# A change to a kernel

A Trainium2 kernel in Tile for eight cores. Each change is traced through the code before it is run; then its result is given, and at the end why.

## The inputs

From the reference program:

~~~python
kernel_name = 'mk_cond_seq_d1_seqx_r4_7206e9'
~~~

The reference program's inputs, by name, type and shape, before any split over the cores:

~~~text
x: bfloat16 [16, 256, 256]
cond_1024: bfloat16 [16, 256]
L0_cond_W_ada: bfloat16 [256, 256]
L0_cond_b_ada: bfloat16 [256]
L0_cond_ln1_g: bfloat16 [256]
L0_cond_ln1_b: bfloat16 [256]
L0_cond_Wqkv: bfloat16 [3072, 256]
L0_cond_qn_g: bfloat16 [64]
L0_cond_qn_b: bfloat16 [64]
L0_cond_kn_g: bfloat16 [64]
L0_cond_kn_b: bfloat16 [64]
L0_cond_Wout: bfloat16 [256, 1024]
L0_cond_mlp_g: bfloat16 [256]
L0_cond_mlp_b: bfloat16 [256]
L0_cond_Wgate: bfloat16 [8, 256]
L0_cond_fc1s: bfloat16 [8, 1024, 256]
L0_cond_b1s: bfloat16 [8, 1024]
L0_cond_fc2s: bfloat16 [8, 256, 1024]
L0_cond_b2s: bfloat16 [8, 256]
~~~

## The kernel

This version passes the check below.

~~~python
import ml_dtypes
import numpy as np
import concourse.bass as bass
import concourse.tile as tile
from concourse import mybir
from concourse.replica_groups import CoreAddress, get_dma_mask_from_physical, logical_to_physical_core_id
from concourse.kernels.custom_comms.mesh import tile_mesh_allgather_device, tile_mesh_alltoall_device
BF = mybir.dt.bfloat16
F32 = mybir.dt.float32
AF = mybir.ActivationFunctionType
ALU = mybir.AluOpType
AX = mybir.AxisListType
ALL = ("core_a", "core_b", "hbm")
GROUPS = [list(range(8))]
def input_shard_spec():
    return {
        "x": (ALL, None, None),
        "cond_1024": (ALL, None),
        "L0_cond_fc1s": (ALL, None, None),
        "L0_cond_fc2s": (ALL, None, None),
    }
I32 = mybir.dt.int32
C0, DC = -0.45, 0.1
NS = 112
HN = 4 * NS
def _vpos(c):
    def jj(c):
        return c % 4 if c < 8 else (c + 2) % 4
    half = jj(c) // 2
    return jj(c), half, [k for k in range(16) if jj(k) // 2 == half].index(c)
def _consts():
    p = np.arange(128)
    a = {}
    a["ident"] = np.eye(128)
    blk = (p[:, None] // 64) == (p[None, :] // 64)
    a["cblk"] = np.eye(128) - blk / 64.0
    ob = np.zeros((128, 38))
    for o in (6, 14):
        ob[:64, o] = 1 / 64
        ob[64:, o + 1] = 1 / 64
    a["ob"] = ob
    b = {}
    b["tri"] = (p[:, None] < p[None, :]).astype(float)
    b["iota"] = np.tile(p[None, :].astype(float), (128, 1))
    sel = np.zeros((128, 8, 128))
    for c in range(16):
        j, half, idx = _vpos(c)
        for h in range(2):
            for o in (0, 8):
                sel[32 * j + o + 2 * (c // 4) + h, idx, h * 64:(h + 1) * 64] = 1
    f = {}
    f["identf"] = np.eye(128)
    f["cgrid"] = np.tile((C0 + DC * np.arange(16))[None, :], (128, 1))
    f["k32"] = ((p[:, None] % 32) == np.arange(32)[None, :]).astype(float)
    f["mlo"] = -(((p[:, None] % 32) // 8) == 1).astype(float)
    f["tv"] = (p % 32)[:, None] * 32.0 ** -(np.arange(5) + 1.0)[None, :]
    return a, b, {"sel": sel}, f
def _pack(d, dt):
    offs, arrs, o = {}, [], 0
    for k, v in d.items():
        v2 = v.reshape(v.shape[0], -1)
        offs[k] = (o, v.shape)
        o += v2.shape[1]
        arrs.append(v2)
    return np.ascontiguousarray(np.concatenate(arrs, 1).astype(dt)), offs, o
def _ind():
    ind = np.zeros((8, 8, NS))
    for e in range(8):
        ind[e, e] = 1
    return ind.reshape(8, 8 * NS).astype(ml_dtypes.bfloat16)
def kernel(tc, ins, outs):
    nc = tc.nc
    V, S, P, T, G = nc.vector, nc.scalar, nc.gpsimd, nc.tensor, nc.sync
    I = {k.replace("L0_cond_", ""): v for k, v in ins.items()}
    x, cond = I["x"], I["cond_1024"]
    out = outs[0]
    from contextlib import ExitStack
    with ExitStack() as st:
        sb = st.enter_context(tc.tile_pool(name="sb", bufs=1))
        wk = st.enter_context(tc.tile_pool(name="wk", bufs=2))
        s1x = ExitStack()
        s1 = s1x.enter_context(tc.tile_pool(name="s1", bufs=1))
        s0x = ExitStack()
        s0 = s0x.enter_context(tc.tile_pool(name="s0", bufs=1))
        ps = st.enter_context(tc.tile_pool(name="ps", bufs=1, space=bass.MemoryType.PSUM))
        def psA(dt=F32, shape=None, nm="psA"):
            return ps.tile(shape or [128, 1024], dt, name=nm, tag="A", bufs=2)
        def psB(dt=F32, shape=None, nm="psB"):
            return ps.tile(shape or [128, 512], dt, name=nm, tag="B", bufs=3)
        def psC(dt=F32, shape=None, nm="psC"):
            return ps.tile(shape or [128, 512], dt, name=nm, tag="C", bufs=1)
        packs = {}
        loads = []
        cnames = ["ca", "cbb", "csel", "cf"]
        for d, nm in zip(_consts(), cnames):
            f32 = nm == "cf"
            arr, offs, n = _pack(d, np.float32 if f32 else ml_dtypes.bfloat16)
            t = sb.tile([128, n], F32 if f32 else BF, name=nm)
            loads.append((t, nc.inline_tensor(arr, "const_" + nm)))
            for k, (o, sh) in offs.items():
                m = int(np.prod(sh[1:]))
                ap = t[:, o:o + m]
                packs[k] = ap.rearrange("p (a b) -> p a b", a=sh[1]) if len(sh) == 3 else ap
        K = packs
        def cload(eng, i):
            t, src = loads[i]
            eng.dma_start(out=t[0:src.shape[0]], in_=src[:, :])
        vec = s0.tile([32, 256], BF, name="vec")
        V.memset(vec[:], 0.0)
        vec2 = s0.tile([32, 256], BF, name="vec2")
        V.memset(vec2[:], 0.0)
        dum = sb.tile([128, 512], BF, name="dum")
        V.memset(dum[:], 0.0)
        ind = sb.tile([128, 8, NS], BF, name="ind")
        b1s = sb.tile([128, 1024], BF, name="b1s")
        b2s = sb.tile([128, 256], BF, name="b2s")
        x_sb = sb.tile([128, 4, 256], BF, name="x_sb")
        xv = x[:, :, :].rearrange("b (p j) d -> p b (j d)", j=2)
        G.dma_start(out=x_sb[:].rearrange("p (b j) d -> p b (j d)", b=2), in_=xv)
        cload(S, 0)
        cnd = sb.tile([2, 256], BF, name="cnd")
        S.dma_start(out=cnd[:], in_=cond[:, :])
        for i, nm in enumerate(["ln1_g", "ln1_b", "b_ada"]):
            (P if i % 2 else S).dma_start(out=vec[i:i + 1, :], in_=I[nm][:].unsqueeze(0))
        S.preload_act_table(AF.Exp)
        wada = s0.tile([128, 2, 256], BF, name="wada")
        G.dma_start(out=wada[:], in_=I["W_ada"][:, :].rearrange("(c p) d -> p c d", p=128))
        wqkv = s0.tile([128, 24, 256], BF, name="wqkv")
        wv_ = I["Wqkv"][:, :].rearrange("(c p) d -> p c d", p=128)
        for q, c0 in enumerate([0, 8, 4, 12, 16, 20]):
            G.dma_start(out=wqkv[:, c0:c0 + 4, :], in_=wv_[:, c0:c0 + 4, :])
        cload(G, 2)
        cload(G, 3)
        fc1 = s0.tile([128, 8, 256], BF, name="fc1")
        G.dma_start(out=fc1[:], in_=I["fc1s"][0, :, :].rearrange("(c p) d -> p c d", p=128))
        fc2 = s0.tile([128, 2, 1024], BF, name="fc2")
        G.dma_start(out=fc2[:], in_=I["fc2s"][0, :, :].rearrange("(c p) d -> p c d", p=128))
        for i, nm in enumerate(["qn_g", "qn_b", "kn_g"]):
            G.dma_start(out=vec2[2 + i:3 + i, 0:128].rearrange("p (h d) -> p h d", h=2), in_=I[nm][:].unsqueeze(0).unsqueeze(0).to_broadcast([1, 2, 64]))
        for i, nm in enumerate(["mlp_g", "mlp_b"]):
            G.dma_start(out=vec2[i:i + 1, :], in_=I[nm][:].unsqueeze(0))
        wout = s0.tile([128, 2, 1024], BF, name="wout")
        G.dma_start(out=wout[:], in_=I["Wout"][:, :].rearrange("(c p) d -> p c d", p=128))
        wg = sb.tile([8, 256], BF, name="wg")
        G.dma_start(out=wg[:], in_=I["Wgate"][:, :])
        rst = s0.tile([128, 512], BF, name="rst")
        P.memset(ind[:], 0.0)
        P.memset(b1s[:], 0.0)
        P.memset(b2s[:], 0.0)
        cload(G, 1)
        ind_d = nc.inline_tensor(_ind(), "const_ind")
        G.dma_start(out=ind[0:8].rearrange("p e s -> p (e s)"), in_=ind_d[:, :])
        G.dma_start(out=b1s[0:8, :], in_=I["b1s"][:, :])
        G.dma_start(out=b2s[0:8, :], in_=I["b2s"][:, :])
        ident = K["ident"]
        ones = sb.tile([128, 128], BF, name="ones")
        P.memset(ones[:], 1.0)
        onesf = sb.tile([128, 128], F32, name="onesf")
        P.memset(onesf[:], 1.0)
        o512 = sb.tile([128, 128], BF, name="o512")
        P.memset(o512[:], 1.0 / 512)
        iota8 = sb.tile([128, NS, 8], BF, name="iota8")
        P.tensor_copy(iota8[:], K["iota"][:, 0:NS].unsqueeze(2).to_broadcast([128, NS, 8]))
        epsc = sb.tile([128, 1], F32, name="epsc")
        V.memset(epsc[:], 1e-5)
        vsb = s1.tile([128, 4, 16, 65], BF, name="vsb")
        P.memset(vsb[:, :, :, 64:65], 1.0)
        PE_, DVE_, ACT_ = mybir.EngineType.PE, mybir.EngineType.DVE, mybir.EngineType.Activation
        def transp(dst, src):
            k = src.shape[0]
            T.transpose(dst, src, ident[:k, :k])
        def rsqrt_ops(dst, v, n, iters=2):
            w = wk.tile([128, n], F32, name="nr_w", tag="nr_w")
            vh = wk.tile([128, n], F32, name="nr_vh", tag="nr_vh")
            a = wk.tile([128, n], F32, name="nr_a", tag="nr_a")
            y = wk.tile([128, n], I32, name="nr_y", tag="nr_y")
            yf = y[:].bitcast(F32)
            def s_w(): V.tensor_scalar_add(w[:], v, 1e-5)
            def s_y(): V.tensor_scalar(y[:], w[:].bitcast(I32), 1, None, op0=ALU.logical_shift_right)
            def s_vh(): V.tensor_scalar(vh[:], w[:], -0.5, None, op0=ALU.mult)
            def s_y2(): V.tensor_scalar(y[:], y[:], -1.0, float(0x5F3759DF), op0=ALU.mult, op1=ALU.add)
            steps = [s_w, s_y, s_vh, s_y2]
            for it in range(iters):
                def s_1(): V.tensor_mul(a[:], yf, yf)
                def s_2(): V.tensor_mul(a[:], a[:], vh[:])
                def s_3(last=(it == iters - 1)): V.scalar_tensor_tensor(dst if last else yf, in0=a[:], scalar=1.5, in1=yf, op0=ALU.add, op1=ALU.mult)
                steps += [s_1, s_2, s_3]
            return steps
        def rsqrt_nr(dst, v, n):
            for s_ in rsqrt_ops(dst, v, n):
                s_()
        def ln_stats(src, j, stt, mv):
            V.bn_stats(out=stt[:, j, :], in_=src[:, j, :])
            V.bn_aggr(out=mv[:, j, :], in_=stt[:, j, :])
        fm = ExitStack()
        fm.enter_context(tc.manual_schedule(engines={PE_, DVE_, ACT_}))
        vs = psC(F32, [128, 512])
        def warm(n):
            for _ in range(n):
                T.matmul(vs[:], lhsT=dum[:, 0:128], rhs=dum[:], start=True, stop=True)
        warm(7)
        z = s0.tile([128, 4, 256], BF, name="z")
        stt1 = wk.tile([128, 4, 6], F32, name="stt", tag="stt")
        mv1 = wk.tile([128, 4, 2], F32, name="mv", tag="mv")
        rs1 = wk.tile([128, 4], F32, name="rs", tag="rs")
        for j in range(4):
            V.bn_stats(out=stt1[:, j, :], in_=x_sb[:, j, :])
            if j:
                V.bn_aggr(out=mv1[:, j - 1, :], in_=stt1[:, j - 1, :])
        V.bn_aggr(out=mv1[:, 3, :], in_=stt1[:, 3, :])
        nr = rsqrt_ops(rs1[:], mv1[:, :, 1], 4)
        for s_ in nr[:6]:
            s_()
        sps = psB(BF, [128, 2, 2])
        for kk in range(2):
            transp(sps[:, kk, :], cnd[:, kk * 128:(kk + 1) * 128])
        sg = sb.tile([128, 2, 2], F32, name="sg")
        S.activation(sg[:], sps[:], AF.Exp, scale=-1.0)
        V.tensor_scalar_add(sg[:], sg[:], 1.0)
        nr[6]()
        V.reciprocal(sg[:], sg[:])
        nr[7]()
        wps = psB(BF, [128, 2, 256])
        for c in range(2):
            for kk in range(2):
                transp(wps[:, kk, c * 128:(c + 1) * 128], wada[:, c, kk * 128:(kk + 1) * 128])
        wadaT = s0.tile([128, 2, 256], BF, name="wadaT")
        S.copy(wadaT[:], wps[:])
        vps = psB(BF, [128, 2, 32])
        for kk in range(2):
            transp(vps[:, kk, :], vec[:, kk * 128:(kk + 1) * 128])
        vc = sb.tile([128, 2, 32], F32, name="vc")
        slT = sb.tile([128, 2, 2], BF, name="slT")
        V.tensor_mul(slT[:], sg[:], sps[:])
        nr[8]()
        V.tensor_copy(vc[:], vps[:])
        nr[9]()
        bsum = sb.tile([128, 2, 1], F32, name="bsum")
        V.tensor_add(bsum[:], vc[:, :, 1:2], vc[:, :, 2:3])
        wT = s0.tile([128, 2, 3072], BF, name="wT")
        def centre(c0, engs):
            for kk in range(2):
                tp = psB()
                for c in range(4):
                    T.matmul(tp[:, c * 128:(c + 1) * 128], lhsT=wqkv[:, c0 + c, kk * 128:(kk + 1) * 128], rhs=K["cblk"], start=True, stop=True)
                dst = wT[:, kk, c0 * 128:(c0 + 4) * 128]
                engs[kk](dst, tp[:])
        def x_transp(kk):
            tp = psA(BF, [128, 512])
            for j in range(4):
                transp(tp[:, j * 128:(j + 1) * 128], x_sb[:, j, kk * 128:(kk + 1) * 128])
            S.copy(xT[:, kk, :], tp[:])
        xT = sb.tile([128, 2, 512], BF, name="xT")
        x_transp(0)
        x_transp(1)
        shp = psB(F32, [128, 2, 2])
        for c in range(2):
            for kk in range(2):
                T.matmul(shp[:, c, :], lhsT=wadaT[:, kk, c * 128:(c + 1) * 128], rhs=slT[:, kk, :], start=(kk == 0), stop=(kk == 1))
        centre(0, [S.copy, S.copy])
        shift = sb.tile([128, 2, 2], F32, name="shift")
        for j in range(4):
            V.tensor_scalar(z[:, j, :], x_sb[:, j, :], mv1[:, j, 0:1], rs1[:, j:j + 1], op0=ALU.subtract, op1=ALU.mult)
            if j == 0:
                V.tensor_tensor(out=shift[:], in0=shp[:], in1=bsum[:].to_broadcast([128, 2, 2]), op=ALU.add)
        centre(8, [S.copy, S.copy])
        warm(2)
        hT = s0.tile([128, 2, 512], BF, name="hT")
        tps_ = []
        for kk in range(2):
            tp = psA(BF, [128, 512])
            tps_.append(tp)
            for j in range(4):
                transp(tp[:, j * 128:(j + 1) * 128], z[:, j, kk * 128:(kk + 1) * 128])
        for kk in range(2):
            for b in range(2):
                V.tensor_scalar(hT[:, kk, b * 256:(b + 1) * 256], tps_[kk][:, b * 256:(b + 1) * 256], vc[:, kk, 0:1], shift[:, kk, b:b + 1], op0=ALU.mult, op1=ALU.add)
        qkT = s1.tile([128, 16, 512], BF, name="qkT")
        sqs = {}
        def qk(c):
            qp = psB() if order.index(c) % 3 == 2 else psA(F32, [128, 512])
            for kk in range(2):
                T.matmul(qp[:], lhsT=wT[:, kk, c * 128:(c + 1) * 128], rhs=hT[:, kk, :], start=(kk == 0), stop=(kk == 1))
            S.copy(qkT[:, c, :], qp[:])
            sq = s0.tile([128, 512], BF, name="sq", tag="sq", bufs=7)
            V.tensor_mul(sq[:], qkT[:, c, :], qkT[:, c, :])
            sqs[c] = sq
        def varm(c0):
            for c in range(c0, c0 + 4):
                j = _vpos(c)[0]
                g = c // 4
                T.matmul(vs[32 * j:32 * j + 32, :], lhsT=K["ob"][:, 6 - 2 * g:38 - 2 * g], rhs=sqs.pop(c)[:], start=(c0 == 0), stop=(c0 == 12))
        vT = [None, None]
        def v_transp(kk):
            tp = psB(BF, [128, 1024])
            for c in range(8):
                transp(tp[:, c * 128:(c + 1) * 128], wqkv[:, 16 + c, kk * 128:(kk + 1) * 128])
            V.tensor_copy(wT[:, kk, 2048:3072], tp[:])
        gain = sb.tile([128, 1], F32, name="gain")
        bq = sb.tile([128, 1], F32, name="bq")
        vc2 = sb.tile([128, 2, 32], F32, name="vc2")
        order = [c0 + i for c0 in (0, 8, 4, 12) for i in range(4)]
        for i, c in enumerate(order):
            qk(c)
            if i in (5, 9, 13):
                varm([0, 8, 4][(i - 5) // 4])
            if i == 1:
                centre(4, [V.tensor_copy, S.copy])
            if i == 4:
                centre(12, [V.tensor_copy, S.copy])
            if i == 7:
                S.preload_act_table(AF.Ln)
                v_transp(0)
            if i == 10:
                v_transp(1)
            if i == 13:
                vps2 = psB(BF, [128, 2, 32])
                for kk in range(2):
                    transp(vps2[:, kk, :], vec2[:, kk * 128:(kk + 1) * 128])
                V.tensor_copy(vc2[:], vps2[:])
        def v_proj(j, eng):
            vp = psA()
            for nn in range(2):
                for kk in range(2):
                    T.matmul(vp[:, nn * 512:(nn + 1) * 512], lhsT=hT[:, kk, j * 128:(j + 1) * 128], rhs=wT[:, kk, 2048 + nn * 512:2048 + (nn + 1) * 512], start=(kk == 0), stop=(kk == 1))
            eng(vsb[:, j, :, 0:64], vp[:].rearrange("p (h d) -> p h d", h=16))
        fcT = s0.tile([128, 4096], BF, name="fcT")
        f1v = fcT[:, 0:2048].rearrange("p (k h) -> p k h", k=2)
        f2v = fcT[:, 2048:4096].rearrange("p (c d) -> p c d", c=8)
        def fc_transp(i, eng):
            if i < 2:
                tp = psB(BF, [128, 1024])
                for c in range(8):
                    transp(tp[:, c * 128:(c + 1) * 128], fc1[:, c, i * 128:(i + 1) * 128])
                eng(f1v[:, i, :], tp[:])
            else:
                hh = i - 2
                tp = psB(BF, [128, 4, 256])
                for c4 in range(4):
                    for dc in range(2):
                        c = hh * 4 + c4
                        transp(tp[:, c4, dc * 128:(dc + 1) * 128], fc2[:, dc, c * 128:(c + 1) * 128])
                eng(f2v[:, hh * 4:(hh + 1) * 4, :], tp[:])
        v_proj(0, V.tensor_copy)
        varm(12)
        lnv = s0.tile([128, 512], F32, name="lnv")
        rhi = s0.tile([128, 512], BF, name="rhi")
        S.activation(lnv[:], vs[:], AF.Ln, bias=epsc[:])
        for b in range(2):
            S.activation(lnv[:, b * 256:(b + 1) * 256], lnv[:, b * 256:(b + 1) * 256], AF.Exp, scale=-0.5)
        fc_transp(0, V.tensor_copy)
        fc_transp(1, V.tensor_copy)
        v_proj(1, S.copy)
        V.tensor_mul(gain[:], vc2[:, 0, 2:3], vc2[:, 0, 4:5])
        V.tensor_mul(bq[:], vc2[:, 0, 3:4], vc2[:, 0, 4:5])
        for b in range(2):
            bs = slice(b * 256, (b + 1) * 256)
            V.tensor_copy(rhi[:, bs], lnv[:, bs])
            V.scalar_tensor_tensor(rst[:, bs], in0=rhi[:, bs], scalar=K["mlo"], in1=lnv[:, bs], op0=ALU.mult, op1=ALU.add)
        v_proj(2, S.copy)
        oT = sb.tile([128, 8, 512], BF, name="oT")
        recs = sb.tile([128, 16, 4], F32, name="recs")
        wall = sb.tile([128, 8, 4096], BF, name="wall")
        wgT = sb.tile([128, 2, 8], BF, name="wgT")
        woT = sb.tile([128, 8, 264], BF, name="woT")
        def bcast(c, ts=slice(0, 512)):
            _, half, idx = _vpos(c)
            hs = slice(64 * half, 64 * half + 64)
            bc = psB()
            T.matmul(bc[:, ts], lhsT=K["sel"][hs, idx, :], rhs=rst[hs, ts], start=True, stop=True)
            return bc
        def norm(c, bc, ts=slice(0, 512)):
            if c < 8:
                tmp = s0.tile([128, 512], BF, name="qtmp", tag="qtmp", bufs=3)
                V.scalar_tensor_tensor(tmp[:, ts], in0=qkT[:, c, ts], scalar=gain[:], in1=bc[:, ts], op0=ALU.mult, op1=ALU.mult)
                (V if c < 2 else P).tensor_scalar_add(qkT[:, c, ts], tmp[:, ts], bq[:])
            else:
                V.tensor_mul(qkT[:, c, ts], qkT[:, c, ts], bc[:, ts])
        def scores(u):
            pr, b = u // 2, u % 2
            sp = psA()
            spv = sp[:].rearrange("p (h m n) -> p h m n", h=2, m=2)
            for m in range(2):
                for h in range(2):
                    hp = slice(h * 64, (h + 1) * 64)
                    T.matmul(spv[:, h, m, :], lhsT=qkT[hp, 8 + pr, b * 256 + m * 128:b * 256 + (m + 1) * 128], rhs=qkT[hp, pr, b * 256:(b + 1) * 256], start=True, stop=True)
            pt = s0.tile([128, 2, 2, 256], BF, name="pt", tag="pt", bufs=3)
            S.activation(pt[:].rearrange("p h m n -> p (h m n)"), sp[:], AF.Exp, scale=0.125)
            return pt
        def attend(u, pt):
            pr, b = u // 2, u % 2
            op = psB(F32, [128, 2, 2, 65])
            for n in range(2):
                for h in range(2):
                    for m in range(2):
                        T.matmul(op[:, n, h, :], lhsT=pt[:, h, m, n * 128:(n + 1) * 128], rhs=vsb[:, b * 2 + m, pr * 2 + h, :], start=(m == 0), stop=(m == 1))
            rec = recs[:, u, :].rearrange("p (n h o) -> p n h o", n=2, h=2)
            V.reciprocal(rec, op[:, :, :, 64:65])
            ob = s0.tile([128, 2, 2, 64], BF, name="ob", tag="ob", bufs=3)
            V.tensor_tensor(out=ob[:], in0=op[:, :, :, 0:64], in1=rec.to_broadcast([128, 2, 2, 64]), op=ALU.mult)
            return ob
        def back(u, ob):
            pr, b = u // 2, u % 2
            otp = psC(BF, [128, 256])
            for n in range(2):
                transp(otp[:, n * 128:(n + 1) * 128], ob[:, n, :, :].rearrange("p h d -> p (h d)"))
            (S.copy if u < 9 else V.tensor_copy)(oT[:, pr, b * 256:(b + 1) * 256], otp[:])
        def wo_transp(hh):
            tp = psB(BF, [128, 4, 256])
            for c4 in range(4):
                for dc in range(2):
                    c = hh * 4 + c4
                    transp(tp[:, c4, dc * 128:(dc + 1) * 128], wout[:, dc, c * 128:(c + 1) * 128])
            V.tensor_copy(woT[:, hh * 4:(hh + 1) * 4, 0:256], tp[:])
        def wg_transp():
            gp = psB(BF, [128, 2, 8])
            for kk in range(2):
                transp(gp[:, kk, :], wg[:, kk * 128:(kk + 1) * 128])
            V.tensor_copy(wgT[:], gp[:])
        def wo_gate():
            gps = psB(F32, [128, 8, 8])
            for c in range(8):
                for dc in range(2):
                    T.matmul(gps[:, c, :], lhsT=wout[:, dc, c * 128:(c + 1) * 128], rhs=wgT[:, dc, :], start=(dc == 0), stop=(dc == 1))
            V.tensor_copy(woT[:, :, 256:264], gps[:])
        pts, obs = {}, {}
        t0, t1 = slice(0, 256), slice(256, 512)
        bk, bq_ = bcast(8, t0), bcast(0, t0)
        norm(8, bk, t0)
        norm(0, bq_, t0)
        bk, bq_ = bcast(8, t1), bcast(0, t1)
        norm(8, bk, t1)
        norm(0, bq_, t1)
        pts[0] = scores(0)
        fc_transp(2, V.tensor_copy)
        bk = bcast(9)
        pts[1] = scores(1)
        bq_ = bcast(1)
        norm(9, bk)
        norm(1, bq_)
        v_proj(3, S.copy)
        fc_transp(3, V.tensor_copy)
        tile_mesh_allgather_device(tc, wall[:], fcT[:], "R p f -> S p R f", replica_groups=GROUPS, stream="w")
        fill = {2: wg_transp, 4: lambda: wo_transp(0), 7: lambda: wo_transp(1), 10: wo_gate}
        for u in range(16):
            if 0 < u < 15:
                pts[u + 1] = scores(u + 1)
            if u % 2 == 0 and u // 2 + 2 < 8:
                pr2 = u // 2 + 2
                bk, bq_ = bcast(8 + pr2), bcast(pr2)
                norm(8 + pr2, bk)
            obs[u] = attend(u, pts.pop(u))
            if u:
                back(u - 1, obs.pop(u - 1))
            if u % 2 == 0 and u // 2 + 2 < 8:
                norm(pr2, bq_)
            if u in fill:
                fill[u]()
        back(15, obs.pop(15))
        fm.close()
        x2 = sb.tile([128, 4, 256], F32, name="x2")
        stt2 = sb.tile([128, 4, 6], F32, name="stt2")
        mv2 = sb.tile([128, 4, 2], F32, name="mv2")
        prob = sb.tile([128, 8, 4], F32, name="prob")
        pje = prob[:].rearrange("p e j -> p j e")
        s0x.close()
        s1x.close()
        s2 = st.enter_context(tc.tile_pool(name="s2", bufs=1, reuse_waits="tile"))
        every = s2.tile([128, 7, 4, 256], BF, name="every")
        P.memset(every[:], 0.0)
        vals = nc.dram_tensor("gate_vals", [32, 128], F32)
        man = ExitStack()
        man.enter_context(tc.manual_schedule(engines={PE_, DVE_, ACT_}))
        def idle(n):
            dps = psC(F32, [128, 512])
            for _ in range(n):
                T.matmul(dps[:], lhsT=dum[:, 0:128], rhs=dum[:], start=True, stop=True)
        nmx = sb.tile([128, 4], F32, name="nmx")
        ex = sb.tile([128, 4, 8], F32, name="ex")
        sm = sb.tile([128, 4, 1], F32, name="sm")
        for j in range(4):
            yp = psB(F32, [128, 264])
            for c in range(8):
                T.matmul(yp[:], lhsT=oT[:, c, j * 128:(j + 1) * 128], rhs=woT[:, c, :], start=(c == 0), stop=False)
            for kk in range(2):
                T.matmul(yp[:, 256:264], lhsT=xT[:, kk, j * 128:(j + 1) * 128], rhs=wgT[:, kk, :], start=False, stop=(kk == 1))
            V.tensor_reduce(out=nmx[:, j:j + 1], in_=yp[:, 256:264], axis=AX.X, op=ALU.max, negate=True)
            if j < 3:
                V.tensor_add(x2[:, j, :], yp[:, 0:256], x_sb[:, j, :])
            S.activation(ex[:, j, :], yp[:, 256:264], AF.Exp, bias=nmx[:, j:j + 1], accum_out=sm[:, j, :])
            if j < 3:
                ln_stats(x2, j, stt2, mv2)
            else:
                V.tensor_add(x2[:, j, :], yp[:, 0:256], x_sb[:, j, :])
        S.preload_act_table(AF.Gelu_apprx_tanh)
        V.reciprocal(sm[:], sm[:])
        V.tensor_tensor(out=pje, in0=ex[:], in1=sm[:].to_broadcast([128, 4, 8]), op=ALU.mult)
        rs2 = wk.tile([128, 4], F32, name="rs", tag="rs")
        nr = rsqrt_ops(rs2[:], mv2[:, :, 1], 4)
        pq = sb.tile([128, 2, 8, 4], BF, name="pq")
        V.tensor_scalar_add(pq[:, 0], prob[:], -0.125)
        idle(4)
        ptp = psB(F32, [32, 128])
        T.matmul(ptp[:], lhsT=prob[:].rearrange("p e j -> p (e j)"), rhs=K["identf"], start=True, stop=True)
        probT = sb.tile([32, 128], F32, name="probT")
        V.tensor_mul(pq[:, 1], pq[:, 0], pq[:, 0])
        ln_stats(x2, 3, stt2, mv2)
        nr[0]()
        stp = psB(F32, [128, 16])
        for j in range(4):
            T.matmul(stp[:], lhsT=o512[:], rhs=pq[:, :, :, j].rearrange("p t e -> p (t e)"), start=(j == 0), stop=(j == 3))
        idle(7)
        nr[1]()
        nr[2]()
        m2 = sb.tile([128, 8], F32, name="m2")
        S.activation(m2[:], stp[:, 0:8], AF.Square)
        S.copy(probT[:], ptp[:])
        tile_mesh_alltoall_device(tc, vals[:, :], probT[:], "R (S j) f -> S (R j) f", replica_groups=GROUPS, stream="p")
        vbs = s2.tile([128, 1024], F32, name="vbs")
        vsrc = vals[:, :].flatten().rearrange("(g n) -> g n", g=4).unsqueeze(1).to_broadcast([4, 32, 1024])
        G.dma_start(out=vbs[:], in_=vsrc)
        u1 = sb.tile([128, 8, 4], F32, name="u1")
        V.scalar_tensor_tensor(u1[:], in0=prob[:], scalar=-0.125, in1=stp[:, 0:8].unsqueeze(2).to_broadcast([128, 8, 4]), op0=ALU.add, op1=ALU.subtract)
        nr[3]()
        var = sb.tile([128, 8], F32, name="var")
        V.tensor_sub(var[:], stp[:, 8:16], m2[:])
        nr[4]()
        V.tensor_scalar(var[:], var[:], 1e-14, None, op0=ALU.max)
        nr[5]()
        rdi = sb.tile([128, 8, 1], I32, name="rdi")
        V.tensor_scalar(rdi[:, :, 0], var[:].bitcast(I32), 1, None, op0=ALU.logical_shift_right)
        nr[6]()
        V.tensor_scalar(rdi[:, :, 0], rdi[:, :, 0], -1.0, float(0x5F3759DF), op0=ALU.mult, op1=ALU.add)
        nr[7]()
        V.tensor_tensor(out=u1[:], in0=u1[:], in1=rdi[:].bitcast(F32).to_broadcast([128, 8, 4]), op=ALU.mult)
        nr[8]()
        cmpl = s2.tile([128, 8, 16, 4], BF, name="cmpl")
        V.tensor_tensor(out=cmpl[:], in0=u1[:].unsqueeze(2).to_broadcast([128, 8, 16, 4]), in1=K["cgrid"].unsqueeze(1).unsqueeze(3).to_broadcast([128, 8, 16, 4]), op=ALU.is_ge)
        nr[9]()
        cnp = psB(F32, [128, 8, 16])
        for j in range(4):
            T.matmul(cnp[:], lhsT=ones[:], rhs=cmpl[:, :, :, j], start=(j == 0), stop=(j == 3))
        idle(4)
        nmr = sb.tile([128, 4], F32, name="nmr")
        V.scalar_tensor_tensor(nmr[:], in0=mv2[:, :, 0], scalar=-1.0, in1=rs2[:], op0=ALU.mult, op1=ALU.mult)
        nk = sb.tile([128, 8, 16], F32, name="nk")
        V.tensor_scalar(nk[:], cnp[:], NS + 0.5, DC, op0=ALU.is_gt, op1=ALU.mult)
        nn8 = sb.tile([128, 8, 1], F32, name="nn8")
        V.tensor_reduce(out=nn8[:], in_=nk[:], axis=AX.X, op=ALU.add)
        cand = sb.tile([128, 8, 4], BF, name="cand")
        V.scalar_tensor_tensor(cand[:], in0=nn8[:].to_broadcast([128, 8, 4]), scalar=C0, in1=u1[:], op0=ALU.add, op1=ALU.is_le)
        slp = psB(F32, [128, 8, 4])
        T.matmul(slp[:].rearrange("p e j -> p (e j)"), lhsT=K["tri"], rhs=cand[:].rearrange("p e j -> p (e j)"), start=True, stop=False)
        for s in range(1, 4):
            T.matmul(slp[:, :, s:4], lhsT=ones[:], rhs=cand[:, :, 0:4 - s], start=False, stop=(s == 3))
        off = sb.tile([128, 8, 4], F32, name="off")
        V.tensor_scalar(off[:], cand[:], -1000.0, 1000.0, op0=ALU.mult, op1=ALU.add)
        sltb = sb.tile([128, 4, 1, 8], BF, name="sltb")
        V.tensor_tensor(out=sltb[:, :, 0, :].rearrange("p j e -> p e j"), in0=slp[:], in1=off[:], op=ALU.add)
        idle(3)
        zn = s2.tile([128, 4, 256], BF, name="zn")
        for j in range(4):
            S.activation(zn[:, j, :], x2[:, j, :], AF.Identity, scale=rs2[:, j:j + 1], bias=nmr[:, j:j + 1])
        p3 = sb.tile([128, 8, 4, 3], BF, name="p3")
        pr1 = sb.tile([128, 8, 4], F32, name="pr1")
        P.tensor_copy(p3[:, :, :, 0], prob[:])
        P.tensor_sub(pr1[:], prob[:], p3[:, :, :, 0])
        P.tensor_copy(p3[:, :, :, 1], pr1[:])
        P.tensor_sub(p3[:, :, :, 2], pr1[:], p3[:, :, :, 1])
        D = s2.tile([128, 4, NS, 8], BF, name="D")
        gpk = [psA(F32, [128, 2, 512]), psA(F32, [128, 2, 512])]
        De = s2.tile([128, 4, 8, NS], BF, name="De")
        def de_copy(j):
            S.copy(De[:, j], D[:, j].rearrange("p s e -> p e s"))
        def gt_evac(nn):
            V.tensor_scalar(gT[:, 0, nn], gpk[0][:, nn, 0:HN], vc2[:, 0, 0:1], vc2[:, 0, 1:2], op0=ALU.mult, op1=ALU.add)
            S.activation(gT[:, 1, nn], gpk[1][:, nn, 0:HN], AF.Identity, scale=vc2[:, 1, 0:1], bias=vc2[:, 1, 1:2])
        gT = s2.tile([128, 2, 2, HN], BF, name="gT")
        for j in range(4):
            V.tensor_tensor(out=D[:, j], in0=iota8[:], in1=sltb[:, j].to_broadcast([128, NS, 8]), op=ALU.is_equal)
            if j < 3:
                de_copy(j)
        for nn in range(2):
            for j in range(4):
                for kk in range(2):
                    T.matmul(gpk[kk][:, nn, 0:HN], lhsT=zn[:, j, kk * 128:(kk + 1) * 128], rhs=D[:, j, :, nn * 4:(nn + 1) * 4].rearrange("p s e -> p e s"), start=(j == 0), stop=(j == 3))
            gt_evac(nn)
            if nn == 0:
                de_copy(3)
        lo0 = sb.tile([128, 1], F32, name="lo0")
        P.memset(lo0[:], 0.0)
        srch = {"thr": K["tv"][:, 0:1], "lo": lo0}
        def search_a(r):
            cnt = s2.tile([128, 1], F32, name="cnt", tag="cnt", bufs=2)
            junk = s2.tile([128, 1024], BF, name="junk", tag="junk", bufs=2)
            V.tensor_scalar(junk[:], vbs[:], srch["thr"], None, op0=ALU.is_ge, op1=ALU.add, accum_out=cnt[:])
            cx = s2.tile([128, 32], F32, name="cx", tag="cx", bufs=2)
            V.tensor_scalar(cx[:], K["k32"], cnt[:], None, op0=ALU.mult)
            base = s2.tile([128, 1], F32, name="base", tag="base", bufs=2)
            V.tensor_scalar_add(base[:], srch["lo"][:], -(32.0 ** -(r + 1)))
            srch["cx"], srch["base"] = cx, base
        def search_b(r):
            step = 32.0 ** -(r + 1)
            tot = psC(F32, [128, 32])
            T.matmul(tot[:], lhsT=onesf[:], rhs=srch["cx"][:], start=True, stop=True)
            nk_ = s2.tile([128, 32], F32, name="nk_", tag="nk_", bufs=2)
            nx = s2.tile([128, 1], F32, name="nx", tag="nx", bufs=2)
            V.tensor_scalar(nk_[:], tot[:], 511.5, None, op0=ALU.is_ge, op1=ALU.add, accum_out=nx[:])
            lo = s2.tile([128, 1], F32, name="lo", tag="lo", bufs=2)
            V.scalar_tensor_tensor(lo[:], in0=nx[:], scalar=step, in1=srch["base"][:], op0=ALU.mult, op1=ALU.add)
            srch["lo"] = lo
            if r < 4:
                thr = s2.tile([128, 1], F32, name="thr", tag="thr", bufs=2)
                V.tensor_add(thr[:], lo[:], K["tv"][:, r + 1:r + 2])
                srch["thr"] = thr[:]
        psl = psB(F32, [128, 8, 3])
        psv = sb.tile([128, 8], F32, name="psv")
        def slot_probs():
            for e in range(8):
                for j in range(4):
                    T.matmul(psl[0:NS, e, :], lhsT=De[:, j, e, :], rhs=p3[:, e, j, :], start=(j == 0), stop=(j == 3))
        C = s2.tile([128, 8, 512], BF, name="C")
        def c_part(e2):
            tp = psB(BF, [128, 2, 512])
            for ei in range(2):
                for j in range(4):
                    transp(tp[0:NS, ei, j * 128:(j + 1) * 128], De[:, j, e2 * 2 + ei, :])
            return tp
        def c_copy(e2, tp):
            V.tensor_copy(C[0:NS, e2 * 2:e2 * 2 + 2, :], tp[0:NS])
        y1 = s2.tile([128, 8, 2, HN], BF, name="y1")
        f1a = wall[:, :, 0:2048].rearrange("p e (k h) -> p e k h", k=2)
        f2a = wall[:, :, 2048:4096].rearrange("p e (c d) -> p e c d", c=8)
        hps = {}
        def fc1_half(hc, nn):
            if nn == 0:
                hps[hc] = psA(F32, [128, 2, 512])
            hp_ = hps[hc]
            T.matmul(hp_[:, nn, 0:HN], lhsT=b1s[:, hc * 128:(hc + 1) * 128], rhs=ind[:, nn * 4:(nn + 1) * 4, :].rearrange("p e s -> p (e s)"), start=True, stop=False)
            for e4 in range(4):
                e = nn * 4 + e4
                for kk in range(2):
                    T.matmul(hp_[:, nn, e4 * NS:(e4 + 1) * NS], lhsT=f1a[:, e, kk, hc * 128:(hc + 1) * 128], rhs=gT[:, kk, nn, e4 * NS:(e4 + 1) * NS], start=False, stop=(kk == 1 and e4 == 3))
            if nn:
                S.activation(y1[:, hc], hp_[:, :, 0:HN], AF.Gelu_apprx_tanh)
        def fc1_part(hc):
            fc1_half(hc, 0)
            fc1_half(hc, 1)
        search_a(0)
        fc1_part(0)
        slot_probs()
        search_b(0)
        V.tensor_reduce(out=psv[0:NS], in_=psl[0:NS], axis=AX.X, op=ALU.add)
        search_a(1)
        fc1_part(1)
        tp = c_part(0)
        fc1_half(2, 0)
        search_b(1)
        search_a(2)
        c_copy(0, tp)
        fc1_half(2, 1)
        fc1_part(3)
        search_b(2)
        search_a(3)
        fc1_part(4)
        tp = c_part(1)
        fc1_half(5, 0)
        search_b(3)
        search_a(4)
        c_copy(1, tp)
        fc1_half(5, 1)
        fc1_part(6)
        tp = c_part(2)
        search_b(4)
        tmine = sb.tile([1, 1], F32, name="tmine")
        V.tensor_copy(tmine[:], srch["lo"][0:1, :])
        tall = sb.tile([1, 8, 1], F32, name="tall")
        tile_mesh_allgather_device(tc, tall[:], tmine[:], "R p f -> S p R f", replica_groups=GROUPS, stream="t")
        c_copy(2, tp)
        fc1_part(7)
        c_copy(3, c_part(3))
        Y = s2.tile([128, 8, 256], BF, name="Y")
        wsl = sb.tile([128, 8], F32, name="wsl")
        for e4 in range(2):
            yp = psA(F32, [128, 4, 256])
            for ei in range(4):
                e = e4 * 4 + ei
                es = slice(ei * NS, (ei + 1) * NS)
                T.matmul(yp[0:NS, ei, :], lhsT=ind[:, e, :], rhs=b2s[:], start=True, stop=False)
                for hc in range(8):
                    T.matmul(yp[0:NS, ei, :], lhsT=y1[:, hc, e4, es], rhs=f2a[:, e, hc, :], start=False, stop=(hc == 7))
            if e4 == 0:
                tps = psC(F32, [128, 8])
                T.matmul(tps[:], lhsT=onesf[0:1, :], rhs=tall[:].rearrange("p r f -> p (r f)"), start=True, stop=True)
                V.tensor_tensor(out=wsl[0:NS], in0=psv[0:NS], in1=tps[0:NS], op=ALU.is_ge)
                V.tensor_mul(wsl[0:NS], wsl[0:NS], psv[0:NS])
            for ei in range(4):
                e = e4 * 4 + ei
                if ei % 2:
                    V.tensor_scalar(Y[0:NS, e, :], yp[0:NS, ei, :], wsl[0:NS, e:e + 1], None, op0=ALU.mult)
                else:
                    S.activation(Y[0:NS, e, :], yp[0:NS, ei, :], AF.Copy, scale=wsl[0:NS, e:e + 1])
        ob_ = s2.tile([128, 4, 256], BF, name="ob_")
        ops = [psB(F32, [128, 256]) for _ in range(3)] + [psC(F32, [128, 256])]
        for j in range(4):
            for e in range(4):
                T.matmul(ops[j][:], lhsT=C[0:NS, e, j * 128:(j + 1) * 128], rhs=Y[0:NS, e, :], start=(e == 0), stop=False)
        for j in range(4):
            for e in range(4, 8):
                T.matmul(ops[j][:], lhsT=C[0:NS, e, j * 128:(j + 1) * 128], rhs=Y[0:NS, e, :], start=False, stop=(e == 7))
            V.tensor_add(ob_[:, j, :], ops[j][:], x2[:, j, :])
        man.close()
        ov = out[:, :, :].rearrange("(r b) (p j) d -> p r b (j d)", b=2, j=2)
        with tc.collective(replica_groups=GROUPS, shared_outs=[every[:]], sems=2, stream="o") as cc:
            for arm in tc.SwitchCoreId([mybir.EngineType.Pool], n=128):
                rank = arm.logical % 8
                base = arm.logical - rank
                phys = [logical_to_physical_core_id(base + r, 0) for r in range(8)]
                masks = [get_dma_mask_from_physical(phys[r], phys[0]) for r in range(8)]
                dst = CoreAddress.from_physical(phys[0])
                if rank:
                    for j in range(4):
                        cc.remote_dma(every[:, rank - 1, j, :], ob_[:, j, :], remote_sem=cc.sems[j // 2], pid=dst.pnc, routing_id=dst.rid, dma_engine_mask=masks[rank])
                else:
                    cc.wait_entry_barrier(synchronizes=[every[:]])
                    for b in range(2):
                        cc.wait_inc(cc.sems[b], 2 * sum(bin(m).count("1") for m in masks[1:]), acquire=[every[:, :, b * 2:b * 2 + 2, :]])
        for b in range(2):
            S.dma_start(out=ov[:, 0, b], in_=ob_[:, b * 2:b * 2 + 2, :].rearrange("p j d -> p (j d)"))
            G.dma_start(out=ov[:, 1:8, b], in_=every[:, :, b * 2:b * 2 + 2, :].rearrange("p r j d -> p r (j d)"))
~~~

## The check

Each version is built for the chip and then run in the instruction-level simulator with its race detector on. The run must end, and the outputs must be finite and agree with the reference within bounds. A version can fail by a data race, a semaphore race, a deadlock, NaN or inf, wrong values, a read of memory that it has not written, or a refusal by the build. The simulator fills memory that was never written with NaN and refuses most reads of bytes that still belong to an earlier tile. Tile gives a tile its slot at its first write; tiles of one tag take their slots in the order in which the code first writes them, while other ready work may be reordered; a deadlock over slots is found when the kernel is built.

## Change 1, to the kernel above

~~~diff
--- before.py
+++ after.py
@@ -82,7 +82,8 @@
         s1 = s1x.enter_context(tc.tile_pool(name="s1", bufs=1))
         s0x = ExitStack()
         s0 = s0x.enter_context(tc.tile_pool(name="s0", bufs=1))
-        ps = st.enter_context(tc.tile_pool(name="ps", bufs=1, space=bass.MemoryType.PSUM))
+        psx = ExitStack()
+        ps = psx.enter_context(tc.tile_pool(name="ps", bufs=1, space=bass.MemoryType.PSUM))
         def psA(dt=F32, shape=None, nm="psA"):
             return ps.tile(shape or [128, 1024], dt, name=nm, tag="A", bufs=2)
         def psB(dt=F32, shape=None, nm="psB"):
@@ -149,9 +150,10 @@
         P.memset(b2s[:], 0.0)
         cload(G, 1)
         ind_d = nc.inline_tensor(_ind(), "const_ind")
-        G.dma_start(out=ind[0:8].rearrange("p e s -> p (e s)"), in_=ind_d[:, :])
-        G.dma_start(out=b1s[0:8, :], in_=I["b1s"][:, :])
-        G.dma_start(out=b2s[0:8, :], in_=I["b2s"][:, :])
+        for g in range(4):
+            G.dma_start(out=ind[32 * g:32 * g + 8].rearrange("p e s -> p (e s)"), in_=ind_d[:, :])
+            G.dma_start(out=b1s[32 * g:32 * g + 8, :], in_=I["b1s"][:, :])
+            G.dma_start(out=b2s[32 * g:32 * g + 8, :], in_=I["b2s"][:, :])
         ident = K["ident"]
         ones = sb.tile([128, 128], BF, name="ones")
         P.memset(ones[:], 1.0)
@@ -465,21 +467,29 @@
         pje = prob[:].rearrange("p e j -> p j e")
         s0x.close()
         s1x.close()
+        psx.close()
         s2 = st.enter_context(tc.tile_pool(name="s2", bufs=1, reuse_waits="tile"))
+        ps2 = st.enter_context(tc.tile_pool(name="ps2", bufs=1, space=bass.MemoryType.PSUM, reuse_waits="tile"))
+        def psH(dt=F32, shape=None, nm="psH"):
+            return ps2.tile(shape or [128, 512], dt, name=nm, tag="H", bufs=6)
+        def psK(dt=F32, shape=None, nm="psK"):
+            return ps2.tile(shape or [128, 512], dt, name=nm, tag="K", bufs=1)
+        def psL(dt=F32, shape=None, nm="psL"):
+            return ps2.tile(shape or [128, 512], dt, name=nm, tag="L", bufs=1)
         every = s2.tile([128, 7, 4, 256], BF, name="every")
         P.memset(every[:], 0.0)
         vals = nc.dram_tensor("gate_vals", [32, 128], F32)
         man = ExitStack()
         man.enter_context(tc.manual_schedule(engines={PE_, DVE_, ACT_}))
         def idle(n):
-            dps = psC(F32, [128, 512])
+            dps = psK(F32, [128, 512])
             for _ in range(n):
                 T.matmul(dps[:], lhsT=dum[:, 0:128], rhs=dum[:], start=True, stop=True)
         nmx = sb.tile([128, 4], F32, name="nmx")
         ex = sb.tile([128, 4, 8], F32, name="ex")
         sm = sb.tile([128, 4, 1], F32, name="sm")
         for j in range(4):
-            yp = psB(F32, [128, 264])
+            yp = psH(F32, [128, 264])
             for c in range(8):
                 T.matmul(yp[:], lhsT=oT[:, c, j * 128:(j + 1) * 128], rhs=woT[:, c, :], start=(c == 0), stop=False)
             for kk in range(2):
@@ -500,13 +510,13 @@
         pq = sb.tile([128, 2, 8, 4], BF, name="pq")
         V.tensor_scalar_add(pq[:, 0], prob[:], -0.125)
         idle(4)
-        ptp = psB(F32, [32, 128])
+        ptp = psH(F32, [32, 128])
         T.matmul(ptp[:], lhsT=prob[:].rearrange("p e j -> p (e j)"), rhs=K["identf"], start=True, stop=True)
         probT = sb.tile([32, 128], F32, name="probT")
         V.tensor_mul(pq[:, 1], pq[:, 0], pq[:, 0])
         ln_stats(x2, 3, stt2, mv2)
         nr[0]()
-        stp = psB(F32, [128, 16])
+        stp = psH(F32, [128, 16])
         for j in range(4):
             T.matmul(stp[:], lhsT=o512[:], rhs=pq[:, :, :, j].rearrange("p t e -> p (t e)"), start=(j == 0), stop=(j == 3))
         idle(7)
@@ -537,7 +547,7 @@
         cmpl = s2.tile([128, 8, 16, 4], BF, name="cmpl")
         V.tensor_tensor(out=cmpl[:], in0=u1[:].unsqueeze(2).to_broadcast([128, 8, 16, 4]), in1=K["cgrid"].unsqueeze(1).unsqueeze(3).to_broadcast([128, 8, 16, 4]), op=ALU.is_ge)
         nr[9]()
-        cnp = psB(F32, [128, 8, 16])
+        cnp = psH(F32, [128, 8, 16])
         for j in range(4):
             T.matmul(cnp[:], lhsT=ones[:], rhs=cmpl[:, :, :, j], start=(j == 0), stop=(j == 3))
         idle(4)
@@ -549,7 +559,7 @@
         V.tensor_reduce(out=nn8[:], in_=nk[:], axis=AX.X, op=ALU.add)
         cand = sb.tile([128, 8, 4], BF, name="cand")
         V.scalar_tensor_tensor(cand[:], in0=nn8[:].to_broadcast([128, 8, 4]), scalar=C0, in1=u1[:], op0=ALU.add, op1=ALU.is_le)
-        slp = psB(F32, [128, 8, 4])
+        slp = psH(F32, [128, 8, 4])
         T.matmul(slp[:].rearrange("p e j -> p (e j)"), lhsT=K["tri"], rhs=cand[:].rearrange("p e j -> p (e j)"), start=True, stop=False)
         for s in range(1, 4):
             T.matmul(slp[:, :, s:4], lhsT=ones[:], rhs=cand[:, :, 0:4 - s], start=False, stop=(s == 3))
@@ -568,13 +578,13 @@
         P.tensor_copy(p3[:, :, :, 1], pr1[:])
         P.tensor_sub(p3[:, :, :, 2], pr1[:], p3[:, :, :, 1])
         D = s2.tile([128, 4, NS, 8], BF, name="D")
-        gpk = [psA(F32, [128, 2, 512]), psA(F32, [128, 2, 512])]
+        gpk = [[psH() for _ in range(2)] for _ in range(2)]
         De = s2.tile([128, 4, 8, NS], BF, name="De")
         def de_copy(j):
             S.copy(De[:, j], D[:, j].rearrange("p s e -> p e s"))
         def gt_evac(nn):
-            V.tensor_scalar(gT[:, 0, nn], gpk[0][:, nn, 0:HN], vc2[:, 0, 0:1], vc2[:, 0, 1:2], op0=ALU.mult, op1=ALU.add)
-            S.activation(gT[:, 1, nn], gpk[1][:, nn, 0:HN], AF.Identity, scale=vc2[:, 1, 0:1], bias=vc2[:, 1, 1:2])
+            V.tensor_scalar(gT[:, 0, nn], gpk[nn][0][:, 0:HN], vc2[:, 0, 0:1], vc2[:, 0, 1:2], op0=ALU.mult, op1=ALU.add)
+            S.activation(gT[:, 1, nn], gpk[nn][1][:, 0:HN], AF.Identity, scale=vc2[:, 1, 0:1], bias=vc2[:, 1, 1:2])
         gT = s2.tile([128, 2, 2, HN], BF, name="gT")
         for j in range(4):
             V.tensor_tensor(out=D[:, j], in0=iota8[:], in1=sltb[:, j].to_broadcast([128, NS, 8]), op=ALU.is_equal)
@@ -583,7 +593,7 @@
         for nn in range(2):
             for j in range(4):
                 for kk in range(2):
-                    T.matmul(gpk[kk][:, nn, 0:HN], lhsT=zn[:, j, kk * 128:(kk + 1) * 128], rhs=D[:, j, :, nn * 4:(nn + 1) * 4].rearrange("p s e -> p e s"), start=(j == 0), stop=(j == 3))
+                    T.matmul(gpk[nn][kk][:, 0:HN], lhsT=zn[:, j, kk * 128:(kk + 1) * 128], rhs=D[:, j, :, nn * 4:(nn + 1) * 4].rearrange("p s e -> p e s"), start=(j == 0), stop=(j == 3))
             gt_evac(nn)
             if nn == 0:
                 de_copy(3)
@@ -601,7 +611,7 @@
             srch["cx"], srch["base"] = cx, base
         def search_b(r):
             step = 32.0 ** -(r + 1)
-            tot = psC(F32, [128, 32])
+            tot = psK(F32, [128, 32])
             T.matmul(tot[:], lhsT=onesf[:], rhs=srch["cx"][:], start=True, stop=True)
             nk_ = s2.tile([128, 32], F32, name="nk_", tag="nk_", bufs=2)
             nx = s2.tile([128, 1], F32, name="nx", tag="nx", bufs=2)
@@ -613,15 +623,15 @@
                 thr = s2.tile([128, 1], F32, name="thr", tag="thr", bufs=2)
                 V.tensor_add(thr[:], lo[:], K["tv"][:, r + 1:r + 2])
                 srch["thr"] = thr[:]
-        psl = psB(F32, [128, 8, 3])
+        psl = psL(F32, [128, 8, 3])
         psv = sb.tile([128, 8], F32, name="psv")
-        def slot_probs():
-            for e in range(8):
+        def slot_probs(e0, e1):
+            for e in range(e0, e1):
                 for j in range(4):
                     T.matmul(psl[0:NS, e, :], lhsT=De[:, j, e, :], rhs=p3[:, e, j, :], start=(j == 0), stop=(j == 3))
         C = s2.tile([128, 8, 512], BF, name="C")
         def c_part(e2):
-            tp = psB(BF, [128, 2, 512])
+            tp = psH(BF, [128, 2, 512])
             for ei in range(2):
                 for j in range(4):
                     transp(tp[0:NS, ei, j * 128:(j + 1) * 128], De[:, j, e2 * 2 + ei, :])
@@ -632,76 +642,88 @@
         f1a = wall[:, :, 0:2048].rearrange("p e (k h) -> p e k h", k=2)
         f2a = wall[:, :, 2048:4096].rearrange("p e (c d) -> p e c d", c=8)
         hps = {}
+        def b1_burst(hc0):
+            for i in range(4):
+                hc, nn = hc0 + i % 2, i // 2
+                hps[hc, nn] = psH()
+                T.matmul(hps[hc, nn][:, 0:HN], lhsT=b1s[32 * i:32 * i + 32, hc * 128:(hc + 1) * 128], rhs=ind[32 * i:32 * i + 32, nn * 4:(nn + 1) * 4, :].rearrange("p e s -> p (e s)"), start=True, stop=False)
         def fc1_half(hc, nn):
-            if nn == 0:
-                hps[hc] = psA(F32, [128, 2, 512])
-            hp_ = hps[hc]
-            T.matmul(hp_[:, nn, 0:HN], lhsT=b1s[:, hc * 128:(hc + 1) * 128], rhs=ind[:, nn * 4:(nn + 1) * 4, :].rearrange("p e s -> p (e s)"), start=True, stop=False)
+            hp_ = hps[hc, nn]
             for e4 in range(4):
                 e = nn * 4 + e4
                 for kk in range(2):
-                    T.matmul(hp_[:, nn, e4 * NS:(e4 + 1) * NS], lhsT=f1a[:, e, kk, hc * 128:(hc + 1) * 128], rhs=gT[:, kk, nn, e4 * NS:(e4 + 1) * NS], start=False, stop=(kk == 1 and e4 == 3))
-            if nn:
-                S.activation(y1[:, hc], hp_[:, :, 0:HN], AF.Gelu_apprx_tanh)
-        def fc1_part(hc):
-            fc1_half(hc, 0)
-            fc1_half(hc, 1)
+                    T.matmul(hp_[:, e4 * NS:(e4 + 1) * NS], lhsT=f1a[:, e, kk, hc * 128:(hc + 1) * 128], rhs=gT[:, kk, nn, e4 * NS:(e4 + 1) * NS], start=False, stop=(kk == 1 and e4 == 3))
+            S.activation(y1[:, hc, nn], hp_[:, 0:HN], AF.Gelu_apprx_tanh)
+        def fc1_four(hc0):
+            b1_burst(hc0)
+            for nn in range(2):
+                for hc in (hc0, hc0 + 1):
+                    fc1_half(hc, nn)
         search_a(0)
-        fc1_part(0)
-        slot_probs()
+        fc1_four(0)
         search_b(0)
-        V.tensor_reduce(out=psv[0:NS], in_=psl[0:NS], axis=AX.X, op=ALU.add)
         search_a(1)
-        fc1_part(1)
-        tp = c_part(0)
-        fc1_half(2, 0)
+        slot_probs(0, 4)
+        fc1_four(2)
         search_b(1)
         search_a(2)
-        c_copy(0, tp)
-        fc1_half(2, 1)
-        fc1_part(3)
+        slot_probs(4, 8)
+        V.tensor_reduce(out=psv[0:NS], in_=psl[0:NS], axis=AX.X, op=ALU.add)
+        tp = c_part(0)
+        fc1_four(4)
         search_b(2)
         search_a(3)
-        fc1_part(4)
+        c_copy(0, tp)
         tp = c_part(1)
-        fc1_half(5, 0)
+        fc1_four(6)
         search_b(3)
         search_a(4)
         c_copy(1, tp)
-        fc1_half(5, 1)
-        fc1_part(6)
-        tp = c_part(2)
+        Y = s2.tile([128, 8, 256], BF, name="Y")
+        wsl = sb.tile([128, 8], F32, name="wsl")
+        yps = {}
+        def b2_burst(e0):
+            for i in range(4):
+                e = e0 + i
+                if i % 2 == 0:
+                    yps[e // 2] = psH(F32, [128, 2, 256])
+                T.matmul(yps[e // 2][0:NS, i % 2, :], lhsT=ind[32 * i:32 * i + 32, e, :], rhs=b2s[32 * i:32 * i + 32, :], start=(i % 2 == 0), stop=False)
+        def fc2_part(e):
+            es = slice((e % 4) * NS, (e % 4 + 1) * NS)
+            for hc in range(8):
+                T.matmul(yps[e // 2][0:NS, e % 2, :], lhsT=y1[:, hc, e // 4, es], rhs=f2a[:, e, hc, :], start=False, stop=(hc == 7 and e % 2 == 1))
+        def y_evac(e2):
+            for e in (2 * e2, 2 * e2 + 1):
+                if e % 2:
+                    V.tensor_scalar(Y[0:NS, e, :], yps[e2][0:NS, 1, :], wsl[0:NS, e:e + 1], None, op0=ALU.mult)
+                else:
+                    S.activation(Y[0:NS, e, :], yps[e2][0:NS, 0, :], AF.Copy, scale=wsl[0:NS, e:e + 1])
+        b2_burst(0)
+        fc2_part(0)
+        fc2_part(1)
         search_b(4)
         tmine = sb.tile([1, 1], F32, name="tmine")
         V.tensor_copy(tmine[:], srch["lo"][0:1, :])
         tall = sb.tile([1, 8, 1], F32, name="tall")
         tile_mesh_allgather_device(tc, tall[:], tmine[:], "R p f -> S p R f", replica_groups=GROUPS, stream="t")
-        c_copy(2, tp)
-        fc1_part(7)
+        c_copy(2, c_part(2))
+        fc2_part(2)
+        fc2_part(3)
         c_copy(3, c_part(3))
-        Y = s2.tile([128, 8, 256], BF, name="Y")
-        wsl = sb.tile([128, 8], F32, name="wsl")
-        for e4 in range(2):
-            yp = psA(F32, [128, 4, 256])
-            for ei in range(4):
-                e = e4 * 4 + ei
-                es = slice(ei * NS, (ei + 1) * NS)
-                T.matmul(yp[0:NS, ei, :], lhsT=ind[:, e, :], rhs=b2s[:], start=True, stop=False)
-                for hc in range(8):
-                    T.matmul(yp[0:NS, ei, :], lhsT=y1[:, hc, e4, es], rhs=f2a[:, e, hc, :], start=False, stop=(hc == 7))
-            if e4 == 0:
-                tps = psC(F32, [128, 8])
-                T.matmul(tps[:], lhsT=onesf[0:1, :], rhs=tall[:].rearrange("p r f -> p (r f)"), start=True, stop=True)
-                V.tensor_tensor(out=wsl[0:NS], in0=psv[0:NS], in1=tps[0:NS], op=ALU.is_ge)
-                V.tensor_mul(wsl[0:NS], wsl[0:NS], psv[0:NS])
-            for ei in range(4):
-                e = e4 * 4 + ei
-                if ei % 2:
-                    V.tensor_scalar(Y[0:NS, e, :], yp[0:NS, ei, :], wsl[0:NS, e:e + 1], None, op0=ALU.mult)
-                else:
-                    S.activation(Y[0:NS, e, :], yp[0:NS, ei, :], AF.Copy, scale=wsl[0:NS, e:e + 1])
+        b2_burst(4)
+        fc2_part(4)
+        fc2_part(5)
+        tps = psK(F32, [128, 8])
+        T.matmul(tps[:], lhsT=onesf[0:1, :], rhs=tall[:].rearrange("p r f -> p (r f)"), start=True, stop=True)
+        V.tensor_tensor(out=wsl[0:NS], in0=psv[0:NS], in1=tps[0:NS], op=ALU.is_ge)
+        V.tensor_mul(wsl[0:NS], wsl[0:NS], psv[0:NS])
+        for e2 in range(3):
+            y_evac(e2)
+        fc2_part(6)
+        fc2_part(7)
+        y_evac(3)
         ob_ = s2.tile([128, 4, 256], BF, name="ob_")
-        ops = [psB(F32, [128, 256]) for _ in range(3)] + [psC(F32, [128, 256])]
+        ops = [psH(F32, [128, 256]) for _ in range(4)]
         for j in range(4):
             for e in range(4):
                 T.matmul(ops[j][:], lhsT=C[0:NS, e, j * 128:(j + 1) * 128], rhs=Y[0:NS, e, :], start=(e == 0), stop=False)
~~~

### Trace

1. Hunks in order.
 - `ps` moves onto its own stack `psx`.
 - `ind`, `b1s`, `b2s` rows 0-7 are replicated at partitions 32, 64, 96.
 - `psx.close()` precedes a new PSUM pool `ps2`: tags H (6 bufs), K (1), L (1).
 - `idle`, `yp`, `ptp`, `stp`, `cnp`, `slp` move to K or H.
 - `gpk` becomes four one-bank tiles indexed `[nn][kk]`.
 - `tot` goes to K, `psl` to L, and `slot_probs` is split in two.
 - `c_part` goes to H; fc1 becomes `b1_burst` plus `fc1_half` on one-bank tiles, with one Gelu per half.
 - fc2 becomes `b2_burst`, `fc2_part`, `y_evac`, with two experts per bank; `ops` takes four H tiles.

2. PSUM space. The old pool was A 2×2 banks, B 3, C 1, which is 8. The new one is H 6 × 2 KiB, K 1, L 1, also 8. `[128, 2, 256]` fp32 is 2048 bytes and `[128, 2, 512]` bf16 is 2048 bytes: one bank each. Does any use of `psA`, `psB` or `psC` remain after the close? Every former call below it is rewritten, so no tile outlives its pool.

3. Replicated biases. `P.memset(ind[:], 0.0)` and its two siblings write all 128 partitions, then four DMAs each write rows 32g to 32g+7. Each 32-row operand therefore holds eight live rows and 24 zero rows. One burst matmul per output region adds the bias once, so the four copies are not summed fourfold. NaN is excluded, since every read byte has a writer.

4. `gpk`. The list is built nn-major, and the first writes come as (0,0), (0,1), (1,0), (1,1): the same order. `gt_evac(nn)` reads `gpk[nn][0]` and `gpk[nn][1]`, the pair just filled. Width 448 is below 512. The indices agree.

5. H slots: can they deadlock? Number the tiles from `fc1_four(2)`: four are 0-3, tp(0) is 4, `fc1_four(4)` 5-8, tp(1) 9, `fc1_four(6)` 10-13, yps0 and yps1 14-15, tp(2) 16, tp(3) 17, yps2 and yps3 18-19, ops 20-23.
 - First trip: tile 5 needs the slot of the tile one before number 0, read by a Gelu in `fc1_four(0)`.
 - Middle: tp(0) is read by `c_copy(0, tp)`, which is coded before tile 10. The copy that reads tp(1) is likewise coded before tile 15.
 - Last: yps0 is evacuated by `y_evac(0)`, coded before tile 20. At the peak, yps0-3 plus tp(2) and tp(3) are six.
 Each required reader precedes the claimant in code, and those readers do not depend on later TensorE work. `y_evac` needs `tps`, which needs `tall`, fed by `search_b(4)` before it. No cycle is found.

6. K slot. `idle` tiles have no reader. Each `tot` is read by the `nk_` instruction within its own `search_b`, and `tps` by the `wsl` comparison. The next K tile always follows that reader.

7. `psl`. `slot_probs(0, 4)` and `(4, 8)` keep each expert's four matmuls together, so a `start` clearing bits touches only finished groups. The reduction to `psv` now comes after the second call, and `wsl` reads `psv` later still. All 24 columns are written first.

8. `b1_burst(0)`. i=0: hc 0, nn 0, rows 0-31; i=1: hc 1, nn 0, rows 32-63; i=2: hc 0, nn 1, rows 64-95; i=3: hc 1, nn 1, rows 96-127. Each calls `psH()`, giving four row tiles and four banks. The following `fc1_half` matmuls contract over all 128 rows, which overlap the rows of each burst matmul, so they are not a disjoint row tile beside it. `start=True` opens the bank and the eight accumulating matmuls add onto written columns. The Gelu on 448 columns comes after the stop. This one is sound.

9. `b2_burst(0)` flags. i=0: `start=(i % 2 == 0)` clears the bank's bits over the four written quadrants and writes columns 0-255. i=1 has no start, finds bits clear in columns 256-511, and overwrites. Later `fc2_part(0)` and `fc2_part(1)` accumulate. In issue order the arithmetic is right, so wrong indices are not the question.

10. `b2_burst(0)` banks: do two row tiles meet in one bank? i=0 allocates `yps[0]` and runs `lhsT=ind[0:32, 0, :]`, writing partitions 0-111, bytes 0-1023. i=1 allocates nothing, because only `i % 2 == 0` does. It runs `lhsT=ind[32:64, 1, :]` and writes partitions 0-111, bytes 1024-2047, of the same bank. The operands sit in row groups 0 and 1, which the array can run concurrently. The Trainium skill's PSUM page says different row tiles cannot access one bank at the same time and that software must synchronize them. It reports a collision error at four or more fp32 columns per matmul; here there are 256. Disjoint columns do not help, as the unit is bank × quadrant.

11. Does anything order the two? They are adjacent on TensorE with no instruction between. Tile gives two TensorE instructions queue order only, which it states is not enough across row tiles. The TensorE page of the Trainium skill does say matmuls start and end in program order, but also that row-tiled ones overlap with starts about 4 ns apart; in-order ends do not prevent overlapping writes. The second depends on the first for its cleared bits too. Nothing closes the suspicion.

12. Elsewhere in the kernel: `scores` alternates 64-row halves, yet `spv[:, h, m, :]` puts h=0 and h=1 in separate 2 KiB banks. `bcast` uses a fresh tile per call. The sharing in `b2_burst` is new. It recurs for i=2 and i=3 (rows 64 and 96, `yps[1]`) and for both pairs of `b2_burst(4)`.

13. Remaining places. `y_evac` reads one bank from ScalarE and VectorE, which Tile's bank tracking serializes. `Y` and `C` are written before `ops` reads them: `c_copy` runs for 0 to 3, and `y_evac` for 0 to 3. `tps` has K=1, alone in its bank.

14. Weighing. Space, slots, values and written bytes hold. The one fault is `b2_burst`: adjacent 32-row matmuls from different row groups writing one bank with nothing ordering them, on every schedule. The forecast is a PSUM bank conflict reported as a data race, first at `yps[0]`. The remaining doubt is whether the detector models row-tile overlap.

Verdict before the run: it fails with a data race (chance of passing: 17 in 100).

### Result

The version failed with a data race.

~~~text
concourse.bass_interp.WorkerRaceCondition: Worker process crashed during simulation: 1 (exit code 1), 2 (exit code 1), 3 (exit code 1), 4 (exit code 1), 5 (exit code 1), 6 (exit code 1), 7 (exit code 1), 8 (exit code 1)
Worker 1 raised bass_rust.PsumBankConflict: PSUM bank conflict (core 0): PE WRITE(psH_1579) and the earlier PE WRITE(psH_1579) both use PSUM bank 4, partitions 0-31, and nothing orders them: the earlier instruction is PE instruction #1481 and engine PE is only synchronized with PE instructions through #1390. PSUM collision: two Tensor Engine matmuls from different row tiles (stationary operands at SBUF partitions 0 and 32, tiling mode 32x128) write the same PSUM bank quadrant (partitions 0-111 and 0-111) without ordering. The PE array runs different row tiles of one tiling mode concurrently; o [cut]
Prior Instruction I-1580 :  PE Matmult wait:S[DVE_88]>=204 out=[dt.float32@psH_1579_set:[[512, 112], [1, 256]]] in=[dt.bfloat16@b2s_121_set:[[256, 32], [1, 256]], dt.bfloat16@ind_119_set:[[896, 32], [1, 112]]] start_tensor_calc=True stop_tensor_calc=False tile_size=(32, 128) tile_position=(0, 0) ldweights=False  layer=timed_kernel
Current Instruction I-1581 :  PE Matmult wait:S[DMAHW5_88]>=64 out=[dt.float32@psH_1579_set+256:[[512, 112], [1, 256]]] in=[dt.bfloat16@b2s_121_set+8192:[[256, 32], [1, 256]], dt.bfloat16@ind_119_set+28784:[[896, 32], [1, 112]]] start_tensor_calc=False stop_tensor_calc=False tile_size=(32, 128) tile_position=(32, 0) ldweights=False  layer=timed_kernel
Prior Instruction Traceback:
File "kernel.py", line 701, in kernel
b2_burst(0)
File "kernel.py", line 690, in b2_burst
T.matmul(yps[e // 2][0:NS, i % 2, :], lhsT=ind[32 * i:32 * i + 32, e, :], rhs=b2s[32 * i:32 * i + 32, :], start=(i % 2 == 0), stop=False)
~~~

## Trying a fix

Step 10 found this fault: I-1580 is expert 0 at stationary partition 0 and I-1581 is expert 1 at partition 32, both writing psH_1579 in bank 4, partitions 0-111. A repair can give each bank one row tile; rows `32 * (i // 2)` do so for both bursts.

~~~diff
--- before.py
+++ after.py
@@ -688,5 +688,6 @@
                 if i % 2 == 0:
                     yps[e // 2] = psH(F32, [128, 2, 256])
-                T.matmul(yps[e // 2][0:NS, i % 2, :], lhsT=ind[32 * i:32 * i + 32, e, :], rhs=b2s[32 * i:32 * i + 32, :], start=(i % 2 == 0), stop=False)
+                r0 = 32 * (i // 2)
+                T.matmul(yps[e // 2][0:NS, i % 2, :], lhsT=ind[r0:r0 + 32, e, :], rhs=b2s[r0:r0 + 32, :], start=(i % 2 == 0), stop=False)
         def fc2_part(e):
             es = slice((e % 4) * NS, (e % 4 + 1) * NS)
~~~

Experts 0 and 1 both use rows 0-31, and experts 2 and 3 rows 32-63 with another bank, so queue order suffices inside each bank. Every row group holds the same biases, so values, flags and slots stay. The full-height matmuls of `fc2_part` follow in the same bank, as in the fc1 pattern that ran before the message. A hidden fault in the later `ops` or output code is the remaining risk, and it looks small. Chance of passing: 88 in 100.

The patched version passed the check.

The run confirms that both bursts pass with one row group per bank, `b2_burst(4)` included; the patched version was not run on a chip. The patch cures the fault. It gives up part of the change: a burst now uses two row groups instead of four, and rows 64-71 and 96-103 of `b2s` are loaded but no longer read. No other place shows the slip.

## Why change 1 failed

The deciding rule is on the Trainium skill's PSUM page: matmuls from different row tiles may not write one bank and quadrant at once, and disjoint columns do not help. The kernel before the change also shared a bank between experts, but its bias matmul used all 128 rows of `ind` and `b2s`, a single row tile. A chip would be harmed: the page measured error 1004 from four fp32 columns up, and here there are 256.

The trace in hindsight. The forecast was right. Step 10 decided it, and step 11 found nothing that orders the pair.

Recounted: H tiles 14-19 are six; partitions 0-111 touch all four quadrants.

The result settles the doubt of step 14: the detector does model row-tile overlap. The failing run stopped before the other three pairs named in step 12, so no run reported them; the patched version puts each of those pairs in one row group. The slot order of step 5 got past the build in the failing version, and the patched version keeps it and passed.

To carry over. When a full-height matmul is cut into 32-row pieces so that they run side by side, check that no two pieces from different row groups, neighbours or not, write the same PSUM bank and quadrant unless something beyond queue order separates them; disjoint columns and queue order are not enough.
